# A change to a kernel

A Trainium2 kernel in Tile. Each change is traced through the code before it is run; then its result is given, and at the end why.

## The inputs

From the reference program:

~~~python
kernel_name = 'mk_adj_preln_d1_adj_768_a9e594'
def setup_inputs(seed: int = 0):
    np.random.seed(seed)
    _w = jnp.asarray
    def _rec_inputs():
        import jax
        import jax.numpy as jnp
        _gk = jax.random.key(seed)
        x = -0.0004039 + 1 * jax.random.normal(jax.random.fold_in(_gk, 1), (128, 64, 768), jnp.float32)
        _a = jax.random.bernoulli(jax.random.fold_in(_gk, 2), 0.0625, (128, 64, 64))
        _a = jnp.logical_or(_a, jnp.swapaxes(_a, -1, -2))
        _a = jnp.logical_or(_a, jnp.eye(64, dtype=bool))
        _af = _a.astype(jnp.float32)
        adj = _af
        return x, adj
    x, adj = _rec_inputs()
    def _L0_gnn_setup():
        import jax, jax.numpy as jnp
        import numpy as np
        B, S, H, L = (32, 512, 768, 2)
        def _layer_norm(z, a, b, eps=0.001):
            mu = jnp.mean(z, axis=-1, keepdims=True)
            sigma = jnp.std(z, axis=-1, keepdims=True, ddof=1)
            return (z - mu) / (sigma + eps) * a + b
        key = jax.random.key(seed)
        ks = jax.random.split(key, 6)
        hidden_state = jax.random.normal(ks[0], (B, S, H), dtype=jnp.float32)
        adjacency_matrix = (jax.random.uniform(ks[1], (B, S, S)) < 0.2).astype(jnp.float32)
        W_left = 0.05 * jax.random.normal(ks[2], (L, H, H), dtype=jnp.float32)
        W_right = 0.05 * jax.random.normal(ks[3], (L, H, H), dtype=jnp.float32)
        W_lin = 0.05 * jax.random.normal(ks[4], (L, H, H), dtype=jnp.float32)
        b_lin = jnp.zeros((L, H), dtype=jnp.float32)
        ln_a = jnp.ones((L, H), dtype=jnp.float32)
        ln_b = jnp.zeros((L, H), dtype=jnp.float32)
        return {'hidden_state': hidden_state, 'adjacency_matrix': adjacency_matrix, 'W_left': W_left, 'W_right': W_right, 'W_lin': W_lin, 'b_lin': b_lin, 'ln_a': ln_a, 'ln_b': ln_b}
    _L0_gnn_all = _L0_gnn_setup()
    _L0_gnn_in = {k: v for k, v in _L0_gnn_all.items() if k in ('W_left', 'W_right', 'W_lin', 'b_lin', 'ln_a', 'ln_b', )}
    del _L0_gnn_all
    return {
        "x": x,
        "adj": adj,
        "L0_gnn_W_left": _L0_gnn_in["W_left"],
        "L0_gnn_W_right": _L0_gnn_in["W_right"],
        "L0_gnn_W_lin": _L0_gnn_in["W_lin"],
        "L0_gnn_b_lin": _L0_gnn_in["b_lin"],
        "L0_gnn_ln_a": _L0_gnn_in["ln_a"],
        "L0_gnn_ln_b": _L0_gnn_in["ln_b"],
    }
~~~

## The kernel

This version passes the check below. Lines that stand in the diff are not repeated here, as marked.

~~~python
import math
from collections import deque
from contextlib import ExitStack
import concourse.bass as bass
import concourse.tile as tile
from concourse import mybir
from concourse._compat import with_exitstack
from concourse.masks import make_identity
F32 = mybir.dt.float32
I32 = mybir.dt.int32
AF = mybir.ActivationFunctionType
ALU = mybir.AluOpType
@with_exitstack
def kernel_body(
    ctx: ExitStack,
    tc: tile.TileContext,
    x: bass.AP,
    adj2: bass.AP,
    w_left: bass.AP,
    w_right: bass.AP,
    w_lin: bass.AP,
    b_lin: bass.AP,
    ln_a: bass.AP,
    ln_b: bass.AP,
    out: bass.AP,
):
    nc = tc.nc
    B, S, H = x.shape
# ... lines 29 to 42 stand in the diff
    wpool = ctx.enter_context(tc.tile_pool(name="weights", bufs=1))
    big = ctx.enter_context(tc.tile_pool(name="big", bufs=2))
    stat = ctx.enter_context(tc.tile_pool(name="stat", bufs=4))
    dram = ctx.enter_context(tc.tile_pool(name="dram", bufs=1, space=bass.MemoryType.DRAM))
    ps_st = ctx.enter_context(tc.tile_pool(name="ps_st", bufs=1, space=bass.MemoryType.PSUM))
    ps_aux = ctx.enter_context(tc.tile_pool(name="ps_aux", bufs=2, space=bass.MemoryType.PSUM))
# ... lines 49 to 118 stand in the diff
        return t
    KEPT = [[dram.tile([P, C, T], F32, name=f"h{l}_{u}") for u in range(NB)] for l in range(L)]
    ROWS = [dram.tile([NBB, S, H], F32, name=f"z_{u}") for u in range(NB)]
    ATT = [[dram.tile([P, Q, S], F32, name=f"att{l}_{u}") for u in range(NB)] for l in range(L)]
    ident = const.tile([P, P], F32, name="ident")
    make_identity(nc, ident)
    eps_in = const.tile([P, 1], F32, name="eps_in")
    nc.gpsimd.memset(eps_in, EPS_IN)
    floor = const.tile([P, 1], F32, name="floor")
    nc.gpsimd.memset(floor, 1e-30)
    diff = const.tile([P, S], I32, name="diff")
    tri = const.tile([P, 2, S], F32, name="tri")
    for h in range(PAIR):
        r = slice(h * S, (h + 1) * S)
        nc.gpsimd.iota(diff[r], pattern=[[-1, S]], base=0, channel_multiplier=1)
    nc.vector.tensor_scalar(tri[:, 0, :], diff, 0.0, None, op0=ALU.is_le)
    nc.vector.tensor_scalar(tri[:, 1, :], diff, 0.0, None, op0=ALU.is_gt)
    def mean_var(mv, halves):
        st = stat.tile([P, 2, 6], F32, name="st")
        for n in range(2):
            nc.vector.bn_stats(st[:, n, :], halves[n])
        nc.vector.bn_aggr(mv, st)
    XR = {}
    def load_rows(l, u, pool, engines=(nc.sync, nc.sync)):
        XR[l, u] = []
        if (l, u) == (0, 0):
            rows = x.rearrange("(n k h) s f -> n k (h s) f", k=Q, h=PAIR)
            for g in range(2):
                t = pool.tile([P, 2, H], F32, name="x", bufs=2)
                for k in range(2):
                    engines[k].dma_start(t[:, k, :], rows[0, 2 * g + k])
                    XR[l, u].append(t[:, k, :])
            return
        for g in range(2):
            t = pool.tile([P, 2, H], F32, name="x", bufs=2)
            for a in range(4):
                i = 4 * g + a
                src = x[u * NBB + i] if l == 0 else ROWS[u][i]
                nc.sync.dma_start(t[a * 32:(a + 1) * 32], src.rearrange("(k j) h -> j k h", k=2))
            XR[l, u].extend([t[:, 0, :], t[:, 1, :]])
    def load_h(which, l, u):
        ht = HT[which, l, u] = big.tile([P, C, T], F32, name="ht")
        nc.sync.dma_start(ht, KEPT[l][u])
    def affine(which, l, u, step=1):
        def part(c0):
# ... lines 164 to 173 stand in the diff
            rs = stat.tile([P, Q], F32, name="rs0", bufs=2)
            nb = stat.tile([P, Q], F32, name="nb0", bufs=2)
            def scale(q0, q1):
                nc.scalar.activation(sd[:, q0:q1], mv[:, q0:q1, 1], AF.Sqrt, bias=eps_in)
                nc.vector.reciprocal(rs[:, q0:q1], sd[:, q0:q1])
                nc.vector.scalar_tensor_tensor(nb[:, q0:q1], mv[:, q0:q1, 0], -1.0, rs[:, q0:q1],
                                               op0=ALU.mult, op1=ALU.mult)
            def norm(q):
                nc.scalar.activation(xr[q], xr[q], AF.Relu, bias=nb[:, q:q + 1], scale=rs[:, q:q + 1])
# ... lines 183 to 194 stand in the diff
                p = ps_aux.tile([P, 2, T], F32, name="aux")
                for c in range(2):
                    for q in range(Q):
                        nc.tensor.transpose(p[:, c, q * P:(q + 1) * P],
                                            xr[q][:, (c0 + c) * P:(c0 + c + 1) * P], ident)
                for c in range(2):
# ... lines 201 to 209 stand in the diff
            for a in range(4):
# ... lines 211 to 297 stand in the diff
                    nc.vector.tensor_mul(v, v, adj[:, :, 1, :])
                    s = stat.tile([P, Q], F32, name="s", bufs=2)
                    nc.vector.reduce_sum(s, v, axis=mybir.AxisListType.X)
                    yield
                    nc.vector.tensor_scalar_add(s, s, EPS_ATT)
# ... lines 303 to 309 stand in the diff
                    for a in range(4):
# ... lines 311 to 388 stand in the diff
                    load_h(2, l, u)
                AT[u] = sp.tile([P, Q, S], F32, name="at", bufs=3)
                nc.sync.dma_start(AT[u], ATT[l][u])
            def context(u, r):
                hl, at = HL[u], AT[u]
                lo, hi = slice(0, S), slice(S, P)
                cx = [ps_aux.tile([P, 2, T], F32, name="aux") for _ in range(2)]
                for n in range(2):
                    for (j, k, i) in ((lo, 0, lo), (hi, 0, hi), (lo, 1, hi), (hi, 1, lo)):
                        q = r + 2 * k
                        m = n if j == lo else 1 - n
                        nc.tensor.matmul(cx[k][i, m, :HH], at[j, q, :], hl[j, q, m * HH:(m + 1) * HH],
                                         start=True, stop=True)
                return [c[:, :, :HH] for c in cx]
            def batch(r, k, h):
                return 4 * (h if k == 0 else 1 - h) + r + 2 * k
            XS = {}
            def residual(u, r):
                XS[u, r] = [sp.tile([P, H], F32, name="xr", bufs=2) for _ in range(2)]
                for k in range(2):
                    for h in range(PAIR):
                        nc.sync.dma_start(XS[u, r][k][h * S:(h + 1) * S], x[u * NBB + batch(r, k, h)])
            def finish(u, r):
                cx = context(u, r)
# ... lines 413 to 419 stand in the diff
                rs = stat.tile([P, 2], F32, name="rs1")
# ... lines 421 to 548 stand in the diff
    pass_one(1, {1: one_aside(1)})
    pass_two(1, {})
def kernel(x, adj, L0_gnn_W_left, L0_gnn_W_right, L0_gnn_W_lin, L0_gnn_b_lin, L0_gnn_ln_a, L0_gnn_ln_b):
    import numpy as np
    import concourse.bacc as bacc
    from concourse.bass_utils import run_bass_kernel_spmd
    x, adj = np.asarray(x), np.asarray(adj)
    given = {
        "x": x,
        "adj2": np.stack([adj.transpose(0, 2, 1), adj], axis=2),
        "w_left": np.asarray(L0_gnn_W_left).transpose(0, 2, 1),
        "w_right": np.asarray(L0_gnn_W_right).transpose(0, 2, 1),
        "w_lin": np.asarray(L0_gnn_W_lin).transpose(0, 2, 1),
        "b_lin": np.asarray(L0_gnn_b_lin),
        "ln_a": np.asarray(L0_gnn_ln_a),
        "ln_b": np.asarray(L0_gnn_ln_b),
    }
    nc = bacc.Bacc("TRN2", target_bir_lowering=False, num_devices=1)
    arrays, args = {}, []
    for name, a in given.items():
        arrays[f"in_{name}_dram"] = a = np.ascontiguousarray(a)
        args.append(nc.dram_tensor(f"in_{name}_dram", a.shape, mybir.dt.from_np(a.dtype), kind="ExternalInput").ap())
    args.append(nc.dram_tensor("out_0_dram", x.shape, F32, kind="ExternalOutput").ap())
    with tile.TileContext(nc) as tc:
        kernel_body(tc, *args)
    r = run_bass_kernel_spmd(nc, [arrays], core_ids=[0])
    return r.results[0]["out_0_dram"]
~~~

## The check

Each version is built for the chip and then run in the instruction-level simulator with its race detector on. The run must end, and the outputs must be finite and agree with the reference within bounds. A version can fail by a data race, a semaphore race, a deadlock, NaN or inf, wrong values, a read of memory that it has not written, or a refusal by the build. The simulator fills memory that was never written with NaN and refuses most reads of bytes that still belong to an earlier tile. Tile gives a tile its slot at its first write; tiles of one tag take their slots in the order in which the code first writes them, while other ready work may be reordered; a deadlock over slots is found when the kernel is built.

## Change 1, to the kernel above

~~~diff
--- before.py
+++ after.py
@@ -29,14 +29,15 @@
     L = w_lin.shape[0]
     P = 128
     C = H // P
-    CH = C // 2
     HH = H // 2
+    K2 = 2
+    D = K2 * P
     PAIR = P // S
     Q = 4
     T = Q * P
     TH = T // 2
     NB = B * S // T
-    assert L == 2 and PAIR == 2 and C == 6 and HH <= 512
+    assert L == 2 and PAIR == 2 and C == 3 * K2 and TH == D
     EPS_IN, EPS_LN, EPS_ATT = 1e-5, 1e-3, 1e-10
     ISTEMPER = 1.0 / math.sqrt(H)
     const = ctx.enter_context(tc.tile_pool(name="const", bufs=1))
@@ -49,70 +50,100 @@
     ctx.enter_context(tc.manual_schedule())
     NBB = T // S
     adj_t = adj2.rearrange("(n h s) j k i -> n h j s (k i)", h=PAIR, s=Q)
-    queue = deque()
+    plan = {}
     idle = deque()
     none = [None]
-    def pump(n):
-        for _ in range(n):
-            f = queue.popleft() if queue else None
-            if f is None and idle:
-                f = idle.popleft()
+    def put(slot, *fs):
+        plan.setdefault(slot, []).extend(fs)
+    def put_all(slot, fs, step=1):
+        for f in fs:
+            if f is not None:
+                put(slot, f)
+            slot += step
+        return slot
+    def run(slot):
+        if slot in plan:
+            for f in plan.pop(slot):
+                f()
+        elif idle:
+            f = idle.popleft()
             if f is not None:
                 f()
-    def flush():
-        while queue:
-            pump(1)
     SRC = {"l": w_left, "r": w_right, "n": w_lin}
+    RAW = {9: (2, 1), 8: (0, 1), 13: (2, 0), 12: (1, 1), 3: (0, 2), 10: (1, 2), 11: (0, 0), 6: (1, 0), 14: (2, 2)}
+    W_SUMS = ((9, "+", 9, 8), (5, "+", 8, 13), (8, "+", 8, 12), (0, "+", 8, 13), (4, "+", 3, 10),
+              (11, "+", 11, 13), (1, "+", 4, 11), (7, "+", 6, 10), (6, "-", 12, 6), (12, "-", 14, 12),
+              (12, "-", 12, 9), (6, "+", 6, 5), (2, "-", 9, 14), (10, "-", 14, 10), (10, "-", 10, 9),
+              (3, "+", 3, 11), (7, "+", 7, 3))
+    T_SUMS = (("ta", "+", "B0", "B2"), ("u1", "-", "B3", "B2"), ("u2", "-", "u1", "B0"), ("u0", "-", "B5", "B4"),
+              ("u3", "-", "B1", "u0"), ("td", "+", "B3", "B4"), ("tb", "-", "B5", "B1"), ("te", "-", "B0", "u3"),
+              ("tc", "+", "B1", "u2"), ("tg", "+", "B2", "B4"), ("tf", "+", "B3", "B5"))
+    ORDER = ((8, "X", "ta", "+2"), (5, "Z", "u1", "-0+2"), (0, "X", "u2", "+3"), (1, "Y", "u3", "-3"),
+             (12, "X", "B3", "-5"), (6, "V", "B0", "-2"), (2, "X", "td", "-4"), (4, "Y", "tb", "+1"),
+             (10, "X", "B4", "+0-2"), (7, "V", "B1", "+3"), (3, "X", "u0", "+1-3"), (11, "Y", "te", "+0"),
+             (13, "V", "tc", "-1"), (9, "Z", "tg", "+4"), (14, "V", "tf", "+5"))
+    FIRST = {0: ("X", 8), 1: ("Z", 5), 3: ("Y", 1), 5: ("V", 6), 9: ("V", 7), 12: ("V", 13)}
     W = {}
     def load_w(l, kind):
         v = SRC[kind][l].rearrange("(c p) o -> p c o", p=P)
-        t = {}
-        for s in ("A11", "A21", "A22", "A12", "S1", "S2", "S4"):
-            t[s] = wpool.tile([P, CH, HH], F32, name=f"w_{kind}_{s}")
-        for s in ("A11", "A21", "A22", "A12"):
-            i, o = int(s[2]) - 1, int(s[1]) - 1
-            nc.sync.dma_start(t[s], v[:, i * CH:(i + 1) * CH, o * HH:(o + 1) * HH])
-        W[l, kind] = t
+        t = W[l, kind] = [wpool.tile([P, K2, D], F32, name=f"w_{kind}_{s}") for s in range(len(ORDER))]
+        for s, (i, j) in RAW.items():
+            nc.sync.dma_start(t[s], v[:, j * K2:(j + 1) * K2, i * D:(i + 1) * D])
     def centre(l):
         t = W[l, "n"]
-        for a, b in (("A11", "A21"), ("A12", "A22")):
-            m = stat.tile([P, 2, CH], F32, name="wm", bufs=2)
-            idle.extend(none * 2)
-            def means(a=a, b=b, m=m):
-                nc.vector.reduce_sum(m[:, 0], t[a], axis=mybir.AxisListType.X)
-                nc.vector.reduce_sum(m[:, 1], t[b], axis=mybir.AxisListType.X)
+        for j in range(3):
+            blocks = [s for s, (_, jj) in RAW.items() if jj == j]
+            m = stat.tile([P, 3, K2], F32, name="wm", bufs=2)
+            def means(blocks=blocks, m=m):
+                for n, s in enumerate(blocks):
+                    nc.vector.reduce_sum(m[:, n], t[s], axis=mybir.AxisListType.X)
                 nc.vector.tensor_add(m[:, 0], m[:, 0], m[:, 1])
+                nc.vector.tensor_add(m[:, 0], m[:, 0], m[:, 2])
                 nc.vector.tensor_scalar_mul(m[:, 0], m[:, 0], 1.0 / H)
+            idle.extend(none * (12 if j == 0 else 2))
             idle.append(means)
-            for s in (a, b):
-                idle.extend(none * 2)
+            for s in blocks:
+                idle.extend(none * 3)
                 idle.append(lambda s=s, m=m: nc.gpsimd.tensor_sub(
-                    t[s], t[s], m[:, 0].unsqueeze(2).to_broadcast([P, CH, HH])))
-    def sums_w(l, kind, eng, to, apart=0):
+                    t[s], t[s], m[:, 0].unsqueeze(2).to_broadcast([P, K2, D])))
+    def added(eng, o, sign, a, b):
+        (eng.tensor_add if sign == "+" else eng.tensor_sub)(o, a, b)
+    def sums_w(l, kind, eng):
         t = W[l, kind]
-        t["S3"] = t["A21"]
-        for o, f, a, b in (("S1", "tensor_add", "S3", "A22"), ("S2", "tensor_sub", "S1", "A11"),
-                           ("S3", "tensor_sub", "A11", "S3"), ("S4", "tensor_sub", "A12", "S2")):
-            to.extend(none * apart)
-            to.append(lambda o=o, f=f, a=a, b=b: getattr(eng, f)(t[o], t[a], t[b]))
-    ORDER = (("X", "A11", "B11"), ("Y", "S2", "T2"), ("Z", "S1", "T1"), ("V", "S3", "T3"),
-             ("X", "A12", "B21"), ("Z", "S4", "B22"), ("V", "A22", "T4"))
+        return [lambda o=o, s=s, a=a, b=b: added(eng, t[o], s, t[a], t[b]) for o, s, a, b in W_SUMS]
+    def later(fs, apart):
+        for f in fs:
+            idle.extend(none * apart)
+            idle.append(f)
     HT, TS = {}, {}
     cols = []
     def tokens_of(key):
         ht = HT[key]
-        r = {f"B{i + 1}{t + 1}": ht[:, i * CH:(i + 1) * CH, t * TH:(t + 1) * TH]
-             for i in range(2) for t in range(2)}
+        r = {f"B{2 * j + t}": ht[:, j * K2:(j + 1) * K2, t * TH:(t + 1) * TH] for j in range(3) for t in range(2)}
         r.update(TS.get(key, {}))
         return r
     def sums_t(key, eng=nc.gpsimd):
         ts = TS[key] = {}
-        def sub(o, m, n):
-            ts[o] = big.tile([P, CH, TH], F32, name="ts", bufs=6)
+        def one(o, s, m, n):
+            t = big.tile([P, K2, TH], F32, name="ts", bufs=13)
             b = tokens_of(key)
-            eng.tensor_sub(b[o], b[m], b[n])
-        for o, m, n in (("T1", "B12", "B11"), ("T2", "B22", "T1"), ("T3", "B22", "B12"), ("T4", "B21", "T2")):
-            queue.append(lambda o=o, m=m, n=n: sub(o, m, n))
+            added(eng, t, s, b[m], b[n])
+            ts[o] = t
+        return [lambda x=x: one(*x) for x in T_SUMS]
+    def put_sums_t(key, first, step, base):
+        fs = sums_t(key)
+        put_all(first, fs[:5], step)
+        for f, s in zip(fs[5:], (21, 22, 23, 24, 25, 27)):
+            put(base + s, f)
+    def read(p, to, i, seen):
+        what = ORDER[i][3]
+        for n in range(0, len(what), 2):
+            sign, o = what[n], int(what[n + 1])
+            if o not in seen:
+                seen.add(o)
+                nc.scalar.activation(to(o), p, AF.Copy, scale=1.0 if sign == "+" else -1.0)
+            else:
+                added(nc.vector, to(o), sign, to(o), p)
     def column(name, src):
         t = const.tile([P, C], F32, name=name)
         nc.sync.dma_start(t, src.rearrange("(c p) -> p c", p=P))
@@ -164,10 +195,9 @@
             for c in range(c0, c0 + step):
                 ht = HT[which, l, u][:, c, :]
                 nc.scalar.activation(ht, ht, AF.Relu, bias=cols[1][:, c:c + 1], scale=cols[0][:, c:c + 1])
-        for c in range(0, C if l else 0, step):
-            queue.append(lambda c=c: part(c))
+        return [lambda c=c: part(c) for c in range(0, C if l else 0, step)]
     def transpose_rows(l, u, pool):
-        key, xr = (1, l, u), XR[l, u]
+        key, xr, todo = (1, l, u), XR[l, u], []
         if l == 0:
             mv = stat.tile([P, Q, 2], F32, name="mv0", bufs=2)
             sd = stat.tile([P, Q], F32, name="sd0", bufs=2)
@@ -183,12 +213,12 @@
             stats = [lambda q=q: mean_var(mv[:, q, :], [xr[q][:, :HH], xr[q][:, HH:]]) for q in range(Q)]
             norms = [lambda q=q: norm(q) for q in range(Q)]
             if u:
-                queue.extend(stats + [lambda: scale(0, Q)] + norms)
+                todo.extend(stats + [lambda: scale(0, Q)] + norms)
             else:
                 scales = [lambda q=q: scale(q, q + 1) for q in range(Q)]
-                queue.append(stats[0])
+                todo.append(stats[0])
                 for q in range(Q):
-                    queue.extend(stats[q + 1:q + 2] + [scales[q], norms[q]])
+                    todo.extend(stats[q + 1:q + 2] + [scales[q], norms[q]])
         if (l, u) == (0, 0):
             ht = HT[key] = big.tile([P, C, T], F32, name="ht")
             def turn(c0):
@@ -201,9 +231,9 @@
                     nc.scalar.copy(ht[:, c0 + c, :].rearrange("p (a g s) -> p g a s", a=4, g=2),
                                    p[:, c].rearrange("p (g a s) -> p g a s", a=4, g=2))
             for c in range(0, C, 2):
-                queue.append(lambda c=c: turn(c))
-            queue.append(lambda: nc.sync.dma_start(KEPT[l][u], ht))
-            return
+                todo.append(lambda c=c: turn(c))
+            todo.append(lambda: nc.sync.dma_start(KEPT[l][u], ht))
+            return todo
         xb = pool.tile([P, H // 32, Q, 32], F32, name="xb", bufs=1)
         def store():
             to = KEPT[l][u].rearrange("(b i) c t -> i c b t", b=4)
@@ -211,87 +241,72 @@
                 nc.sync.dma_start(to[:, :, :, a * P:(a + 1) * P],
                                   xb[a * 32:(a + 1) * 32].rearrange("i (c b) q j -> i c b (q j)", b=4))
         for q in range(Q):
-            queue.append(lambda q=q: nc.vector.transpose(
+            todo.append(lambda q=q: nc.vector.transpose(
                 xb[:, :, q, :], xr[q].rearrange("p (b j) -> p b j", j=32)))
-        queue.append(store)
+        todo.append(store)
+        return todo
     def pass_one(l, aside):
         with tc.tile_pool(name=f"one{l}", bufs=2, reuse_waits="tile") as sp:
-            ADJ, WM, CHAIN = {}, {}, {}
+            ADJ, CHAIN, M = {}, {}, {}
             def load_adj(u):
                 ADJ[u] = sp.tile([P, Q, 2, S], F32, name="adj")
                 for h in range(PAIR):
                     nc.sync.dma_start(ADJ[u][h * S:(h + 1) * S].rearrange("p s k i -> p s (k i)"), adj_t[u, h])
-            def masks(u):
-                WM[u] = sp.tile([P, Q, 2, S], F32, name="wm")
-                for k in range(2):
-                    t = tri[:, k].unsqueeze(1).to_broadcast([P, Q, S])
-                    nc.gpsimd.tensor_tensor(WM[u][:, :, k], ADJ[u][:, :, 1 - k], t, op=ALU.mult)
             def softmax(u):
-                return [lambda: next(CHAIN[u], None)] * 6
+                return [lambda: next(CHAIN[u], None)] * 7
             def prepare(u):
-                transpose_rows(l, u, sp)
-                queue.append(lambda: load_h(1, l, u))
+                todo = transpose_rows(l, u, sp)
+                todo.append(lambda: load_h(1, l, u))
                 if u + 1 < NB:
-                    queue.append(lambda: load_rows(l, u + 1, sp))
-                queue.extend(softmax(u - 2) if u > 1 else [])
-                queue.append(lambda: load_adj(u))
-                queue.extend(none * 6)
-                affine(1, l, u)
-                queue.append(lambda: masks(u))
-                sums_t((1, l, u))
-            M = {}
-            def project(u, k, g, between=None):
-                b, w = tokens_of((1, l, u)), W[l, "lr"[k]]
-                bank = {}
-                for i, (at, a, t) in enumerate(ORDER):
-                    new = at not in bank
+                    todo.append(lambda: load_rows(l, u + 1, sp))
+                todo.extend(softmax(u - 2) if u > 1 else [])
+                todo.append(lambda: load_adj(u))
+                todo.extend(none * 9)
+                return todo + affine(1, l, u)
+            def project(u, k, just):
+                b, w = lambda: tokens_of((1, l, u)), W[l, "lr"[k]]
+                bank, seen = {}, set()
+                for i, (at, t, _) in ((i, (o[1], o[2], o[3])) for i, o in enumerate(ORDER)):
+                    new = i in FIRST
                     if new:
-                        bank[at] = ps_st.tile([P, 512], F32, name=at)
-                    p = bank[at][:, :TH]
-                    for c in range(CH):
-                        nc.tensor.matmul(p, w[a][:, c, g * P:(g + 1) * P], b[t][:, c, :],
-                                         start=(new and c == 0), stop=(c == CH - 1),
-                                         skip_group_check=True)
-                    if i == 2 and k == 0 and g == 0:
-                        M[u] = [big.tile([P, CH, T // S, 2, S], F32, name="n") for _ in range(2)]
-                    if i >= 3:
-                        half, first = ((1, 4), (0, 0), (0, 4), (1, 0))[i - 3]
-                        to = M[u][half][:, g, first:first + 4, k, :]
-                        pb = p.rearrange("p (b s) -> p b s", s=S)
-                    if i == 0:
-                        s1 = sp.tile([P, TH], F32, name="s1", bufs=1)
-                        nc.scalar.copy(s1, p)
-                    elif i == 1:
-                        u2 = sp.tile([P, TH], F32, name="u2", bufs=1)
-                        nc.vector.tensor_add(u2, p, s1)
-                    elif i == 2:
-                        u4 = sp.tile([P, TH], F32, name="u4", bufs=1)
-                        nc.vector.tensor_add(u4, p, u2)
-                    elif i == 4:
-                        nc.scalar.copy(to, pb)
-                    else:
-                        nc.vector.tensor_add(to, pb, (u4 if i == 3 else u2).rearrange("p (b s) -> p b s", s=S))
-                    if i == 1 and between:
-                        between()
-                    pump(1)
+                        bank[at] = ps_st.tile([P, 2 * TH], F32, name=at)
+                    p = bank[at].rearrange("p (g t) -> p g t", g=2)
+                    for g in range(2):
+                        for c in range(K2):
+                            nc.tensor.matmul(p[:, g], w[ORDER[i][0]][:, c, g * P:(g + 1) * P], b()[t][:, c, :],
+                                             start=(new and c == 0), stop=(c == K2 - 1), skip_group_check=True)
+                        if g == 0:
+                            run(30 * k + 2 * i)
+                    if i == 0 and k == 0:
+                        if u:
+                            scores(u - 1)
+                        M[u] = sp.tile([P, C, NBB, 2, S], F32, name="m", bufs=1)
+                    read(p.rearrange("p g (b s) -> p g b s", s=S),
+                         lambda o: M[u][:, o // 2 * K2:(o // 2 + 1) * K2, o % 2 * 4:o % 2 * 4 + 4, k, :], i, seen)
+                    for f in just.get(i, ()):
+                        f()
+                    run(30 * k + 2 * i + 1)
             def scores(u):
-                ht, m = HT[1, l, u], M[u]
+                ht, m, adj = HT[1, l, u], M[u], ADJ[u]
                 p = ps_aux.tile([P, 2, T], F32, name="aux")[:, 0].rearrange("p (q m) -> p q m", q=Q)
                 for q in range(Q):
                     for c in range(C):
                         for h in range(PAIR):
                             b = q * PAIR + h
                             nc.tensor.matmul(p[h * S:(h + 1) * S, q, :], ht[:, c, b * S:(b + 1) * S],
-                                             m[c // CH][:, c % CH, b].rearrange("p k j -> p (k j)"),
+                                             m[:, c, b].rearrange("p k j -> p (k j)"),
                                              start=(c == 0), stop=(c == C - 1))
-                wm, adj = WM[u], ADJ[u]
                 def chain():
-                    um = sp.tile([P, Q, 2, S], F32, name="um", bufs=1)
-                    nc.vector.tensor_tensor(um.rearrange("p q k j -> p (q k j)"), p.rearrange("p q m -> p (q m)"),
-                                            wm.rearrange("p q k j -> p (q k j)"), op=ALU.mult)
+                    wm = sp.tile([P, Q, 2, S], F32, name="wm", bufs=1)
+                    for k in range(2):
+                        nc.gpsimd.tensor_tensor(wm[:, :, k], adj[:, :, 1 - k],
+                                                tri[:, k].unsqueeze(1).to_broadcast([P, Q, S]), op=ALU.mult)
                     yield
-                    v = sp.tile([P, Q, S], F32, name="v", bufs=1)
-                    nc.vector.tensor_add(v, um[:, :, 0], um[:, :, 1])
+                    flat = wm.rearrange("p q k j -> p (q k j)")
+                    nc.vector.tensor_tensor(flat, p.rearrange("p q m -> p (q m)"), flat, op=ALU.mult)
+                    yield
+                    v = adj[:, :, 0, :]
+                    nc.vector.tensor_add(v, wm[:, :, 0], wm[:, :, 1])
                     yield
                     nc.scalar.activation(v, v, AF.Exp, scale=ISTEMPER)
                     yield
@@ -303,7 +318,7 @@
                     nc.vector.reciprocal(s, s)
                     nc.vector.tensor_tensor(v, v, s.unsqueeze(2).to_broadcast([P, Q, S]), op=ALU.mult)
                     yield
-                    at = sp.tile([P, 2, Q, 32], F32, name="at", bufs=1)
+                    at = flat[:, :Q * S].rearrange("p (g q i) -> p g q i", g=2, q=Q)
                     nc.vector.transpose(at.rearrange("p g q i -> p q g i"),
                                         v.rearrange("p q (g j) -> p q g j", g=2))
                     to = ATT[l][u].rearrange("(b g j) q (h i) -> b h g j q i", b=2, g=2, h=2)
@@ -311,78 +326,83 @@
                         for g in range(2):
                             nc.sync.dma_start(to[a // 2, a % 2, g], at[a * 32:(a + 1) * 32, g])
                 CHAIN[u] = chain()
+            just = {}
             if l == 0:
                 load_rows(0, 0, sp, (nc.sync, nc.scalar))
                 warm = stat.tile([P, 1], F32, name="warm", bufs=1)
                 nc.scalar.activation(warm, eps_in, AF.Sqrt)
                 load_w(0, "l")
                 load_w(0, "r")
-                transpose_rows(0, 0, sp)
-                flush()
-                sums_t((1, 0, 0), nc.vector)
-                tokens = [queue.popleft() for _ in range(4)]
-                sums_w(0, "l", nc.vector, queue)
-                sums = [queue.popleft() for _ in range(4)]
-                queue.extend(sums[:2] + tokens[:2] + [sums[2], tokens[2], sums[3], tokens[3]])
+                for f in transpose_rows(0, 0, sp):
+                    f()
+                t, w = deque(sums_t((1, 0, 0), nc.vector)), deque(sums_w(0, "l", nc.vector))
+                needs = ("twww", "t", "wt", "ttwww", "wwww", "w", "tw", "t", "ww", "ww", "", "t", "t", "t", "t")
+                for i, what in enumerate(needs):
+                    for f in [(t if c == "t" else w).popleft() for c in what]:
+                        if i < 3:
+                            f()
+                        else:
+                            just.setdefault(i - 3, []).append(f)
+                assert not t and not w
             load_adj(0)
-            queue.append(lambda: masks(0))
-            flush()
             load_rows(l, 1, sp)
             if l == 0:
                 cols.extend([column("a_col", ln_a[0]), column("b_col", ln_b[0])])
             for u in range(NB):
+                slot = 1
                 if u == 0:
-                    queue.extend(none * 4)
                     if l == 0:
-                        sums_w(0, "r", nc.vector, queue, 1)
-                    else:
-                        queue.extend(none * 5)
+                        rs = sums_w(0, "r", nc.gpsimd)
+                        for n in range(0, len(rs), 3):
+                            put(10 + n // 3, *rs[n:n + 3])
+                    slot = 16
                 if u + 1 < NB:
-                    prepare(u + 1)
+                    slot = put_all(slot, prepare(u + 1))
+                    nxt = (1, l, u + 1)
                 else:
-                    queue.extend(none * 6)
-                    queue.append(lambda: load_h(2, l, 0))
-                    queue.extend(softmax(u - 1) + none * 4)
-                    affine(2, l, 0)
-                    sums_t((2, l, 0))
-                late = [queue.pop() for _ in range(2)][::-1]
+                    put(8, lambda: load_h(2, l, 0))
+                    slot = put_all(9, softmax(u - 1) + none * 4 + affine(2, l, 0))
+                    nxt = (2, l, 0)
+                assert slot <= 46
+                put_sums_t(nxt, max(slot, 40), 2 if slot <= 40 else 1, 30)
+                if u in aside:
+                    aside[u]()
                 for k in range(2):
-                    for g in range(CH):
-                        project(u, k, g, (lambda: scores(u - 1)) if u and k == g == 0 else None)
-                        if k == g == 0 and u in aside:
-                            aside[u]()
-                        if k == 1 and g == CH - 2:
-                            flush()
-                            queue.extend(none * 3 + late)
-                flush()
+                    project(u, k, just if k == 0 and u == 0 else {})
+                assert not plan
             scores(NB - 1)
-            queue.extend(softmax(NB - 1))
-            flush()
-            while idle:
-                pump(1)
+            for f in softmax(NB - 1) + list(idle):
+                if f:
+                    f()
+            idle.clear()
     rows = {}
-    def row(name, src, n0, n1, pool):
-        t = rows[name] = pool.tile([P, n1 - n0], F32, name=name, bufs=1)
-        nc.sync.dma_start(t, bass.AP(tensor=src.tensor, offset=src.offset + n0, ap=[[0, P], [1, n1 - n0]]))
+    def row(name, src, n0, n1, to):
+        rows[name] = to
+        nc.sync.dma_start(to, bass.AP(tensor=src.tensor, offset=src.offset + n0, ap=[[0, P], [1, n1 - n0]]))
     def bias(l):
-        row("b1", b_lin[l], 0, HH, big)
-        row("b2", b_lin[l], HH, H, big)
-        b1, b2 = rows["b1"], rows["b2"]
-        bm = stat.tile([P, 2], F32, name="bm", bufs=1)
+        t = big.tile([P, 4, D], F32, name="bias", bufs=1)
+        for i, to in enumerate((1, 2, 0)):
+            row(f"b{i}", b_lin[l], i * D, (i + 1) * D, t[:, to])
+        bm = stat.tile([P, 3], F32, name="bm", bufs=1)
         def centred():
-            nc.vector.reduce_sum(bm[:, 0:1], b1, axis=mybir.AxisListType.X)
-            nc.vector.reduce_sum(bm[:, 1:2], b2, axis=mybir.AxisListType.X)
+            nc.vector.reduce_sum(bm, t[:, :3], axis=mybir.AxisListType.X)
             nc.vector.tensor_add(bm[:, 0:1], bm[:, 0:1], bm[:, 1:2])
+            nc.vector.tensor_add(bm[:, 0:1], bm[:, 0:1], bm[:, 2:3])
             nc.vector.tensor_scalar_mul(bm[:, 0:1], bm[:, 0:1], -1.0 / H)
-            nc.vector.tensor_sub(b2, b2, b1)
-            nc.vector.tensor_scalar_add(b1, b1, bm[:, 0:1])
-        idle.append(centred)
+            nc.vector.tensor_scalar_add(t[:, :3], t[:, :3], bm[:, 0:1])
+        def combined():
+            nc.vector.tensor_add(t[:, 1], t[:, 1], t[:, 0])
+            nc.vector.tensor_add(t[:, 3], t[:, 1], t[:, 2])
+            for n in (0, 2):
+                nc.vector.tensor_scalar_mul(t[:, n], t[:, n], -1.0)
+        later([centred, combined], 6)
+        return t
     def pass_two(l, aside):
         last = l == L - 1
         with tc.tile_pool(name=f"two{l}", bufs=2, reuse_waits="tile") as sp:
             if last:
-                row("a", ln_a[l], 0, H, sp)
-                row("b", ln_b[l], 0, H, sp)
+                for name, src in (("a", ln_a), ("b", ln_b)):
+                    row(name, src[l], 0, H, sp.tile([P, H], F32, name=name, bufs=1))
             AT, HL = {}, {}
             def load(u):
                 if (2, l, u) not in HT:
@@ -413,7 +433,6 @@
                 zs = [sp.tile([P, H], F32, name="z", bufs=2) for _ in range(2)]
                 if last and not u and not r:
                     residual(u, r)
-                xs = XS.get((u, r))
                 two = "p (n d) -> p n d"
                 ss = stat.tile([P, 2], F32, name="ss")
                 sd = stat.tile([P, 2], F32, name="sd1")
@@ -421,128 +440,108 @@
                 for k in range(2):
                     nc.scalar.activation(zs[k].rearrange(two, n=2), cx[k], AF.Square, accum_out=ss[:, k:k + 1])
                 nc.scalar.activation(sd, ss, AF.Sqrt, bias=floor, scale=1.0 / (H - 1.0))
-                nc.vector.tensor_scalar_add(rs, sd, EPS_LN)
-                nc.vector.reciprocal(rs, rs)
-                if last:
-                    def scaled(k):
+                def inverse():
+                    nc.vector.tensor_scalar_add(rs, sd, EPS_LN)
+                    nc.vector.reciprocal(rs, rs)
+                def scaled(k):
+                    if last:
                         nc.vector.scalar_tensor_tensor(
                             zs[k].rearrange(two, n=2), cx[k], rs[:, k:k + 1],
                             rows["a"].rearrange(two, n=2), op0=ALU.mult, op1=ALU.mult)
                         nc.gpsimd.tensor_add(zs[k], zs[k], rows["b"])
-                    def done(k):
+                        return
+                    nc.scalar.activation(zs[k].rearrange(two, n=2), cx[k], AF.Copy, scale=rs[:, k:k + 1])
+                    for h in range(PAIR):
+                        nc.sync.dma_start(ROWS[u][batch(r, k, h)], zs[k][h * S:(h + 1) * S])
+                def done(k):
+                    if last:
+                        xs = XS[u, r]
                         nc.vector.scalar_tensor_tensor(xs[k], zs[k], 0.0, xs[k], op0=ALU.max, op1=ALU.add)
                         for h in range(PAIR):
                             nc.sync.dma_start(out[u * NBB + batch(r, k, h)], xs[k][h * S:(h + 1) * S])
-                    queue.append(lambda: scaled(0))
-                    queue.append(lambda: scaled(1))
-                    queue.append(lambda: None)
-                    queue.append(lambda: done(0))
-                    queue.append(lambda: done(1))
-                    if u < NB - 1 or r == 0:
-                        queue.append(lambda: residual(u + r, 1 - r))
-                    return
-                def scaled(k):
-                    nc.scalar.activation(zs[k].rearrange(two, n=2), cx[k], AF.Copy, scale=rs[:, k:k + 1])
-                    for h in range(PAIR):
-                        nc.sync.dma_start(ROWS[u][batch(r, k, h)], zs[k][h * S:(h + 1) * S])
-                queue.append(lambda: scaled(0))
-                queue.append(lambda: scaled(1))
-            def linear(u, r, before, aside):
+                        if k and (u < NB - 1 or r == 0):
+                            residual(u + r, 1 - r)
+                return [inverse] + [lambda k=k: scaled(k) for k in range(2)] + [lambda k=k: done(k) for k in range(2)]
+            LEFT, AHEAD = [], []
+            PRELOAD = {0: 0, 3: 1, 5: 2, 9: 3}
+            def fresh(i, rs):
+                bank = ps_st.tile([P, 2 * TH], F32, name=FIRST[i][0])
+                b = bank.rearrange("p (r d) -> p r d", r=2)[:, :len(rs)]
+                if i in PRELOAD:
+                    nc.scalar.copy(b, BIAS[:, PRELOAD[i]].unsqueeze(1).to_broadcast([P, len(rs), D]))
+                return b
+            def linear(u, rs, base, ends, more):
                 b, w = tokens_of((2, l, u)), W[l, "n"]
-                if r == 0:
-                    HL[u] = big.tile([P, Q, H], F32, name="n")
-                hl = HL[u]
-                bank = {}
-                for i, (at, a, t) in enumerate(ORDER):
-                    new = at not in bank
-                    if new:
-                        bank[at] = ps_st.tile([P, 512], F32, name=at)
-                    p = bank[at][:, :HH]
-                    for c in range(CH):
-                        nc.tensor.matmul(p, b[t][:, c, r * P:(r + 1) * P], w[a][:, c, :],
-                                         start=(new and c == 0), stop=(c == CH - 1),
-                                         skip_group_check=True)
-                    if i == 0:
-                        s1 = sp.tile([P, HH], F32, name="s1", bufs=1)
-                        nc.vector.tensor_add(s1, p, rows["b1"])
-                    elif i == 1:
-                        u2 = sp.tile([P, HH], F32, name="u2", bufs=1)
-                        nc.vector.tensor_add(u2, p, s1)
-                        u2b = sp.tile([P, HH], F32, name="u2b", bufs=1)
-                        nc.gpsimd.tensor_add(u2b, u2, rows["b2"])
-                    elif i == 2:
-                        u4 = sp.tile([P, HH], F32, name="u4", bufs=1)
-                        nc.vector.tensor_add(u4, p, u2b)
-                    elif i == 3:
-                        nc.vector.tensor_add(hl[:, 2 + r, HH:], p, u4)
-                    elif i == 4:
-                        nc.vector.tensor_add(hl[:, r, :HH], p, rows["b1"])
-                    elif i == 5:
-                        nc.vector.tensor_add(hl[:, 2 + r, :HH], p, u2)
-                    else:
-                        nc.vector.tensor_add(hl[:, r, HH:], p, u2b)
-                    if i == 0 and before:
-                        before()
-                    elif i:
-                        pump(1)
-                    f = aside.popleft() if aside else None
-                    if f:
-                        f()
+                if rs[0] == 0:
+                    HL[u] = sp.tile([P, Q, H], F32, name="hl", bufs=2)
+                hl, seen = HL[u], set()
+                bank = {"X": AHEAD.pop() if AHEAD else fresh(0, rs)}
+                early = {0: 3, 2: 5, 6: 9}
+                for i, (s, at, t, _) in enumerate(ORDER):
+                    if i in FIRST and i not in PRELOAD:
+                        bank[at] = fresh(i, rs)
+                    p = bank[at]
+                    for n, r in enumerate(rs):
+                        for c in range(K2):
+                            nc.tensor.matmul(p[:, n], b[t][:, c, r * P:(r + 1) * P], w[s][:, c, :],
+                                             start=(i in FIRST and i not in PRELOAD and c == 0),
+                                             stop=(c == K2 - 1), skip_group_check=True)
+                        if n == 0:
+                            run(base + 2 * i)
+                    read(p, lambda o: hl[:, o % 2 * 2 + rs[0]:o % 2 * 2 + rs[0] + len(rs), o // 2 * D:(o // 2 + 1) * D],
+                         i, seen)
+                    if i in early:
+                        bank[FIRST[early[i]][0]] = fresh(early[i], rs)
+                    if i == 11 and more:
+                        AHEAD.append(fresh(0, more))
+                    if i in ends:
+                        what, slots = ends[i]
+                        for f, n in zip(finish(*what), slots):
+                            put(n, f)
+                    run(base + 2 * i + 1)
+            BIAS = rows["bias", l]
             load(0)
             for u in range(NB):
-                for r in range(2):
-                    before = None
-                    if u or r:
-                        before = lambda: finish(*((u, 0) if r else (u - 1, 1)))
-                    kept = list(queue)
-                    queue.clear()
-                    beside = deque()
-                    turn = not last and u >= NB - 2
-                    if r == 0:
-                        if u + 1 < NB:
-                            load(u + 1)
-                            if u:
-                                queue.extend(none * 4)
-                                affine(2, l, u + 1, 2)
-                            if turn:
-                                load_rows(1, 0, sp)
-                        elif turn:
-                            queue.append(lambda: load_h(1, 1, 0))
-                        queue.extend(none * (7 - len(queue)))
-                        if u in aside:
-                            loaded = aside[u]()
-                    else:
-                        if u + 1 < NB:
-                            if u == 0:
-                                affine(2, l, 1, 2)
-                            sums_t((2, l, u + 1))
-                            if turn:
-                                transpose_rows(1, 0, sp)
-                        elif turn:
-                            affine(1, 1, 0, 2)
-                            sums_t((1, 1, 0))
-                        if u in aside:
-                            loaded()
-                    beside.extend(queue)
-                    queue.clear()
-                    queue.extend(kept)
-                    linear(u, r, before, beside)
-                    for f in beside:
-                        if f:
+                turn = not last and u >= NB - 2
+                if u + 1 < NB:
+                    load(u + 1)
+                    put_all(9, affine(2, l, u + 1))
+                    put_sums_t((2, l, u + 1), 15, 1, 0)
+                    if turn:
+                        load_rows(1, 0, sp)
+                        put_all(10, transpose_rows(1, 0, sp), 2)
+                    if u in aside:
+                        aside[u]()
+                    ends = {}
+                    if u:
+                        ends = {0: ((u - 1, 0), (6, 7, 8, 11, 12)), 7: ((u - 1, 1), (20, 21, 22, 30, 30))}
+                    linear(u, (0, 1), 0, ends, (0, 1) if u + 2 < NB else (0,))
+                    for n in sorted(plan):
+                        plan[n - 30] = plan.pop(n)
+                else:
+                    if turn:
+                        load_h(1, 1, 0)
+                        put_all(22, affine(1, 1, 0))
+                        put_sums_t((1, 1, 0), 30, 2, 30)
+                    linear(u, (0,), 0, {0: ((u - 1, 0), (12, 13, 15, 19, 21)),
+                                        11: ((u - 1, 1), (35, 36, 37, 45, 47))}, (1,))
+                    linear(u, (1,), 30, {9: ((u, 0), (60,) * 5)}, ())
+                    for f in plan.pop(60, []) + finish(u, 1):
+                        f()
+                    for n in sorted(plan):
+                        for f in plan.pop(n):
                             f()
-            finish(NB - 1, 1)
-            flush()
     def one_aside(l):
         def begin():
             load_w(l, "n")
-            bias(l)
             centre(l)
-            sums_w(l, "n", nc.gpsimd, idle, 2)
+            later(sums_w(l, "n", nc.gpsimd), 3)
+            rows["bias", l] = bias(l)
         return begin
     def two_aside(kind):
         def begin():
             load_w(1, kind)
-            return lambda: sums_w(1, kind, nc.gpsimd, queue)
+            later(sums_w(1, kind, nc.gpsimd), 4)
         return begin
     pass_one(0, {1: one_aside(0)})
     pass_two(0, {1: two_aside("l"), 2: two_aside("r")})
~~~

### Trace

1. The diff, hunk by hunk.
 - Constants: `K2 = 2`, `D = 256`, `TH == D`; H is cut into three blocks of 256 instead of two of 384.
 - `pump`/`queue` become `plan` slots run by `run(slot)`. `RAW`, `W_SUMS`, `T_SUMS`, `ORDER`, `FIRST` describe 15 block products. The weight tags become 15 per kind, each [128, 2, 256].
 - `sums_t`: tag "ts" with 13 slots of [P, 2, 256]. `read` adds a PSUM bank into output blocks.
 - `affine`, `transpose_rows`: return lists instead of queueing.
 - `project`: banks X, Z, Y, V of [P, 512], both `g` halves in one bank; `M[u]` in tag "m", one slot.
 - `scores`: "wm" made inside the chain; `v` aliases `adj`, `at` aliases `flat`.
 - `pass_one`: `needs`, `just`, slot numbers.
 - `bias`, `finish`, `fresh`, `linear`, `pass_two`: biases preloaded into PSUM, "hl" tag, two row groups per bank.

2. Does each weight block exist before it is read? `RAW` loads slots 9, 8, 13, 12, 3, 10, 11, 6, 14. `W_SUMS` then makes 5, 0, 4, 1, 7, 2 from loaded or already made slots: 5 = 8+13, 0 = 8+13 after 8 became 8+12, 4 = 3+10, 1 = 4+11, 7 = 6+10, 2 = 9-14. All nine raw and six new slots are written first; closed by the order of the tuple.

3. Does `needs` issue them in time? It holds 17 `w` and 11 `t`, matching the lengths of both tables, as `assert not t and not w` requires. Product 0 needs slot 8 and `ta`: "twww" gives both. Product 3 needs slot 1 and `u3`: "ttwww" reaches `u0`, `u3`, 4, 11, 1. Product 9 needs slot 7 after `("7","+",3)`: the last "ww" gives 3 and 7. Product 14 needs `tf`, the last `t`. These hold.

4. Can the 13 "ts" slots deadlock? Eleven tiles of the current key leave two slots, so the next key's third tile waits on the current `ta`, read last at product 0 of k=1 (slots 30-31); the next key starts at slot 40 or later. `td` at slot 51 waits on `u3`, read last at product 3 of k=1, whose matmuls precede `run(51)`. `tf` at slot 57 waits on `tc`, read at product 12 (slots 54-55). Each wait is on an earlier read in code order; no cycle.

5. Space in the larger scope, pass two of layer 0. Weights 3 x 15 x 2048 = 92160 bytes. big: ht 2 x 12288, ts 13 x 2048, bias 4096 = 55296. two0: at 3 x 1024, z 2 x 3072, hl 2 x 12288, x 2 x 6144, xb 12288 = 58368 (xr is used only when `last`). Sum 205824 bytes; const and stat add about 2.5 KiB, near 208400. The Trainium skill's SBUF page gives 224 - 16 = 208 KiB, that is 212992 bytes. It fits. PSUM: four one-bank tags plus two "aux" tiles of 4 KiB, eight banks in all.

6. Is the algebra right? Take output block 5, read as "-5" at product 4 and "+5" at product 14. X at product 4 should hold w8·ta + w0·u2 + w12·B3, with w8 = A01+A11, w0 = w8+A20, w12 = A22-A11-A21-A01, ta+u2 = B3. V at product 14 holds A20·(B1+u2) + A22·(B3+B5). V - X = A20·B1 + A21·B3 + A22·B5, which is the wanted block. The identity depends on X having kept products 0 and 2 when product 4 is read.

7. Does X keep them? The bank is `ps_st.tile([P, 2 * TH], F32, name=at)`: 512 fp32 per partition, 2 KiB, one whole bank, with `p[:, 0]` at columns 0-255 and `p[:, 1]` at 256-511. The matmuls carry `start=(new and c == 0)`, inside `for g in range(2)`. Product 0, `new` true, by hand:
 - g=0, c=0: start; bits of the bank cleared, columns 0-255 written, bits set.
 - g=0, c=1: adds.
 - g=1, c=0: start again; columns 256-511 written.
 - g=1, c=1: adds.
 The Trainium skill's PSUM page says that a `first_mm` matmul clears the written-bits, though not the data, of the whole 2 KiB bank on the quadrants it writes, whichever bytes it writes. The output covers 128 partitions, so the third matmul clears the bits of columns 0-255. The data of g=0 stay, and the first `read` at product 0 is right for both halves.

8. Product 2 uses X with `new` false. g=0, c=0 has start false and finds the bits of columns 0-255 clear, so it overwrites: w8·ta is lost from the g=0 half. c=1 finds bits set and adds. g=1 finds its bits set and adds to product 0 as meant. The `read` for "+3" at product 2 therefore takes w0·u2 alone in g=0 and w8·ta + w0·u2 in g=1. Does a later start or write restore it? Products 4, 6, 8, 10 on X all have `new` false; nothing brings it back.

9. The other banks. Z starts at product 1 and is reused at 13: g=0 loses product 1 there. Y starts at 3 and is reused at 7 and 11: g=0 loses product 3. V at product 12 is reused at 14: g=0 loses product 12. V at 5 and 9 is read once and unaffected. `skip_group_check=True` turns off a group check; it alters no bit.

10. `linear` has the same shape. For Z at product 1 and V at 12, `start=(i in FIRST and i not in PRELOAD and c == 0)` is true for n=0 and again for n=1 when `rs` is (0, 1), so n=0 loses its first product. Preloaded banks use no start: `nc.scalar.copy(b, ...)` seeds them, and accumulation needs the bits set. Are they? After pass one, the lost g=0 half of X got its bits back at product 2, of Y at 7, of V at 14, so all columns are set and the seed is kept. In the last group, `rs` of length one touches only columns 0-255, which are set again at V's product 12. That suspicion closes; reliance on seeded bits is sound here.

11. Could the loss be refused or become NaN first? No instruction reads unwritten bytes: overwritten columns hold finite products. `M` blocks are missing terms of the same scale as those kept. Rough sizes: scores stay near single digits to tens after `ISTEMPER`, so `AF.Exp` is unlikely to overflow, and `reciprocal` follows `EPS_ATT`.

12. `M[u]` has one slot, but `scores(u - 1)` is issued before the new tile's first `read`, so its reads precede that write in code. In the chain, `v` overwrites `adj[:, :, 0]` only after `wm` has used both planes, and the later mask reads `adj[:, :, 1, :]`, which is intact. `at` reuses `flat` after the sum into `v`. These hold.

13. Weighing. Certain on every schedule: the second `start` in a shared bank drops the first product from half of X, Y, Z and V. It is met at product 2 of the first projection and corrupts scores, then `hl` in pass two. Nothing else found stops the build or run. The forecast is a finished run with finite, wrong outputs.

Verdict before the run: it gives wrong values (chance of passing: 14 in 100).

### Result

The version deadlocked.

~~~text
DeadlockException: Deadlock detected!
Tile aux_8170 (needed by I-8172, InstMatmult from kernel.py::420) is waiting for a slot of tag 'aux' (without tag= or offset=, a tile's tag is its name) of pool 'ps_aux' (bufs=2); all of that tag's slots are held by aux_8123, aux_8124.
If the tiles on a line above must be live at the same time, raise bufs= for their tag or give some of them another tag.
  line 571, in kernel: with tile.TileContext(nc) as tc:
~~~

## Trying a fix

The message says that aux_8170, first written by matmul I-8172, finds both aux slots held by aux_8123 and aux_8124. In the last group of pass two, `finish(u, 0)` is called at product 9 and puts its five closures, both `scaled` readers included, in slot 60. `plan.pop(60, []) + finish(u, 1)` builds the whole list first, so `context(u, 1)` issues its matmuls before any `scaled` of (u, 0). The readers that would free the two slots stand behind the matmul that needs one. The change's joined loop set this off. A repair can run slot 60 before calling `finish(u, 1)`; a third buffer would not fit in PSUM. Steps 7, 8 and 10 expose another fault behind it: one start per shared bank is needed, so both `start` expressions are mended too.

~~~diff
--- before.py
+++ after.py
@@ -275,5 +275,5 @@
                         for c in range(K2):
                             nc.tensor.matmul(p[:, g], w[ORDER[i][0]][:, c, g * P:(g + 1) * P], b()[t][:, c, :],
-                                             start=(new and c == 0), stop=(c == K2 - 1), skip_group_check=True)
+                                             start=(new and g == 0 and c == 0), stop=(c == K2 - 1), skip_group_check=True)
                         if g == 0:
                             run(30 * k + 2 * i)
@@ -485,5 +485,5 @@
                         for c in range(K2):
                             nc.tensor.matmul(p[:, n], b[t][:, c, r * P:(r + 1) * P], w[s][:, c, :],
-                                             start=(i in FIRST and i not in PRELOAD and c == 0),
+                                             start=(i in FIRST and i not in PRELOAD and n == 0 and c == 0),
                                              stop=(c == K2 - 1), skip_group_check=True)
                         if n == 0:
@@ -527,5 +527,7 @@
                                         11: ((u - 1, 1), (35, 36, 37, 45, 47))}, (1,))
                     linear(u, (1,), 30, {9: ((u, 0), (60,) * 5)}, ())
-                    for f in plan.pop(60, []) + finish(u, 1):
+                    for f in plan.pop(60, []):
+                        f()
+                    for f in finish(u, 1):
                         f()
                     for n in sorted(plan):
~~~

Both readers of the (u, 0) tiles now precede the next context, and its `done` closures also free the two z slots. Each unseeded bank is started once: the second half finds clear bits and overwrites, while the first half keeps its bits. No tile or byte is added. What remains is the seeding of banks by `nc.scalar.copy`, which relies on bits left set, and any slot cycle that the first deadlock hid. Hand counts of the other slots find none, so a pass is likelier than not. Chance of passing: 77 in 100.

The patched version passed the check.

The run confirms that the build ends and the outputs are right with all hunks together; neither `start` hunk was tested alone, and the patched version was not run on a chip. The patch cures the fault and gives up no part of the change. The forecast's "`done` closures also free the two z slots" holds only when `last`; in layer 0 `done` does nothing, and the stores in `scaled` are the last reads of z.

## Why change 1 failed

The deciding rule comes from the code, with `bufs=2`, `tc.manual_schedule()` and Python's evaluation order: in layer 0, where the `scaled` reads run on the same engine as the `AF.Square` of the next `finish` and so stand behind it, both `scaled` closures of one `finish` must be emitted before the next `finish` writes its "aux" pair. Before the change, `pump(1)` ran them during the products that followed each `finish`, and `flush()` ran those of the very last one.

The second rule is the one of steps 7 to 10, from the Trainium skill's PSUM page: where both halves of a bank are accumulated into again later, one start per unseeded bank tile, on the first matmul into either half. A bank seeded by `nc.scalar.copy` takes none, and in a bank whose halves are each finished before the next start, as V at products 5 and 9 of `project`, a second start does no harm.

On a chip. The build stops while the instructions are being ordered, so no program exists and nothing reaches a chip.

The trace in hindsight. No step visited the tail `plan.pop(60, []) + finish(u, 1)`. Step 4 tested slots only for "ts", step 5 counted the two "aux" tiles only for space, and step 13's "Nothing else found stops the build or run" left the order of the "aux" tiles unchecked.

Following "aux" by hand would have shown it: `finish` allocates two tiles as soon as it is called, only its later closures release them, and slot 60 lies past the last `run(base + 2 * i + 1)`, which is `run(59)`.

The repeated `start` of steps 7 to 10 is a second fault by the code and the Trainium skill's PSUM page. The build stopped earlier, so its wrong values were never run, and the patched version has one start per unseeded bank tile. The forecast of a finished run in step 13 and the verdict was false, because the fault met at the build had not been found. The sums in step 5 recount correctly.

To carry over. When deferred closures hold the last reads of a pool's tiles, check that they are emitted before the first write to a later tile of that tag that needs one of the held slots. Remember that a call inside a `for` list expression runs before the loop's first trip.
